# A change to a kernel

A Trainium2 kernel in raw Bass. Each change is traced through the code before it is run; then its result is given, and at the end why.

## The inputs

From the reference program:

~~~python
kernel_name = 'mk_dlrm_tower_d1_rec_r8_ea4f64'
~~~

The reference program's inputs, by name, type and shape:

~~~text
dense_ctx: float32 [1024, 16]
ids: int32 [1024, 32]
tbl_0: float32 [1000, 16]
tbl_1: float32 [12500, 16]
tbl_2: float32 [125000, 16]
tbl_3: float32 [12500, 16]
tbl_4: float32 [125000, 16]
tbl_5: float32 [1250, 16]
tbl_6: float32 [1000, 16]
tbl_7: float32 [1000, 16]
tbl_8: float32 [1250, 16]
tbl_9: float32 [125000, 16]
tbl_10: float32 [1000, 16]
tbl_11: float32 [12500, 16]
tbl_12: float32 [125000, 16]
tbl_13: float32 [125000, 16]
tbl_14: float32 [1000, 16]
tbl_15: float32 [1250, 16]
tbl_16: float32 [125000, 16]
tbl_17: float32 [12500, 16]
tbl_18: float32 [125000, 16]
tbl_19: float32 [12500, 16]
tbl_20: float32 [1000, 16]
tbl_21: float32 [12500, 16]
tbl_22: float32 [125000, 16]
tbl_23: float32 [125000, 16]
tbl_24: float32 [125000, 16]
tbl_25: float32 [1000, 16]
tbl_26: float32 [125000, 16]
tbl_27: float32 [1000, 16]
tbl_28: float32 [1250, 16]
tbl_29: float32 [1000, 16]
tbl_30: float32 [125000, 16]
tbl_31: float32 [12500, 16]
W_top1: float32 [208, 512]
b_top1: float32 [512]
W_top2: float32 [512, 256]
b_top2: float32 [256]
W_top3: float32 [256, 1]
L0_rec_W0: float32 [32, 32, 64]
L0_rec_W1: float32 [32, 64, 64]
L0_rec_W2: float32 [32, 64, 64]
~~~

## The kernel

This version passes the check below. Lines that stand in the diff are not repeated here, as marked.

~~~python
from contextlib import ExitStack
import concourse.bass as bass
from concourse import mybir
F32 = mybir.dt.float32
I32 = mybir.dt.int32
U32 = mybir.dt.uint32
ALU = mybir.AluOpType
RELU = mybir.ActivationFunctionType.Relu
AX_X = mybir.AxisListType.X
B, M, D = 1024, 32, 16
K = 64
# ... lines 12 to 21 stand in the diff
RING = 4
M_BUFS = 3
EDGE = 128
L0_UNITS = 2
PER_ITER = 2 * DVE_UNITS + L0_UNITS
F1, F2 = 512, 256
NCTX = 16
def build(nc, ids, limits, tables, wa, wb, w1, w2, wt1, bt1, wt2, bt2, wt3, dense, out):
    ctx = ExitStack()
    with ctx:
        def sb(name, shape, dt=F32):
            return ctx.enter_context(nc.sbuf_tensor(name, shape, dt))
        def pb(name, shape):
            return ctx.enter_context(nc.psum_tensor(name, shape, F32))
        def sem(name):
            return ctx.enter_context(nc.semaphore(name))
        x0_dram = nc.dram_tensor("x0_scratch", [NP, 2 * M, PAIR], F32).ap()
        ids_sb = sb("ids_sb", [128, NP * GPP], I32)
        lim_sb = sb("lim_sb", [128, 2])
        rows_sb = sb("rows_sb", [128, NP * GPP], U32)
        row_now = [sb(f"row_now{i}", [128, GPP], U32) for i in range(2)]
        gath = [sb(f"gath{i}", [128, GPP, D]) for i in range(2)]
        x_rep = sb("x_rep", [128, PAIR])
        x_rot = sb("x_rot", [128, 4, PAIR])
        x16 = sb("x16", [2 * M, 2, CHUNK])
        m_rep = sb("m_rep", [128, M_BUFS * T, PAIR])
        wa_sb = sb("wa_sb", [128, 5, K])
        wb_sb = sb("wb_sb", [128, 4, K])
        w0_sb = sb("w0_sb", [128, 4, K])
        w_sb = [None, sb("w1_sb", [128, 2, T, K]), sb("w2_sb", [128, 2, T, K])]
        b1_sb = sb("b1_sb", [128, F1 // 128])
        b2_sb = sb("b2_sb", [128, F2 // 128])
        wt3_sb = sb("wt3_sb", [128, F2 // 128])
        state = [sb(f"state{l}", [128, CHUNK]) for l in range(3)]
        z_sb = [sb(f"z{l}_sb", [128, NP, BC]) for l in range(3)]
        xb_pool = [sb(f"xb_pool{l}", [128, PAIR]) for l in range(2)]
        prod = sb("prod", [128, RING, 2, PAIR])
        prod16 = sb("prod16", [2 * M, CHUNK])
        prod_pool = sb("prod_pool", [128, POOL_UNITS, 2, PAIR])
        z01 = x_rot[:, 0, :]
        z2c = x_rot[0:K + NCTX, 1, :]
        wt2_sb = x_rot[:, 2, :].rearrange("p (c f) -> p c f", f=F2)
        wt1a = x_rot[:, 3, 0:F1]
        wt1b = x_rot[0:K + NCTX, 3, F1:2 * F1]
        h1 = prod[:, 0:2, :, :].rearrange("p a b c -> p (a b) c")
        h2 = prod[:, 2, :, :]
        y_sb = prod[0:1, 3, 0, :]
# ... lines 69 to 74 stand in the diff
        w1_in = sem("w1_in")
        w2_in = sem("w2_in")
        top_in = sem("top_in")
        rows_ready = sem("rows_ready")
        w0_summed = sem("w0_summed")
        w0_ready = sem("w0_ready")
        rows_staged = sem("rows_staged")
# ... lines 82 to 87 stand in the diff
        unit_ready = sem("unit_ready")
        unit_used = sem("unit_used")
        p16_ready = sem("p16_ready")
        p16_used = sem("p16_used")
        pool_ready = sem("pool_ready")
        pool_used = sem("pool_used")
        edge_ready = sem("edge_ready")
        rep_ready = sem("rep_ready")
        state_ready = [sem(f"state_ready{l}") for l in range(3)]
        z_ready = [sem(f"z_ready{l}") for l in range(3)]
        xb_ready = [sem(f"xb_ready{l}") for l in range(2)]
        sp_passed = sem("sp_passed")
        pool_passed = sem("pool_passed")
        z_in = [sem(f"z_in{i}") for i in range(2)]
        top_ready = sem("top_ready")
        top_read = sem("top_read")
        h2_ready = sem("h2_ready")
        y_done = sem("y_done")
        y_ready = sem("y_ready")
        out_done = sem("out_done")
        def after(eng, s, count):
            if isinstance(count, int) and count <= 0:
                return
            eng.wait_ge(s, count)
        def apart(eng, mark, s, count):
            eng.wait_ge(s, count)
            if not isinstance(count, int):
                eng.sem_inc(mark, 1)
        def units_before(p):
            if isinstance(p, int) and p == 0:
                return L0_UNITS
            return PER_ITER * p + L0_UNITS - DVE_UNITS - (L0_UNITS if isinstance(p, int) and p == NP else 0)
        def layer2_at(p):
            if isinstance(p, int) and p == NP:
                return 0
            return L0_AT if isinstance(p, int) and p == NP - 1 else L2_AT
        def slot_of(p, par, n):
            if isinstance(p, int):
                return (units_before(p) + n) % RING
            return (PER_ITER * par + L0_UNITS - DVE_UNITS + n) % RING
# ... lines 128 to 144 stand in the diff
            with eng.Fori(first // 2, last // 2) as s:
                for par in range(2):
                    body(2 * s + par, par, s)
            for p in range(last, NP + 1):
                body(p, p % 2, p // 2)
        block = ctx.enter_context(nc.Block())
        @block.sync
        def _(sp):
            sp.dma_start(ids_sb[:, :], ids).then_inc(ids_in, 16)
            sp.dma_start(lim_sb[:, :], limits).then_inc(ids_in, 16)
            sp.dma_start(wa_sb[:, :, :], wa).then_inc(w0_in, 16)
            sp.dma_start(wb_sb[:, :, :], wb).then_inc(w0_in, 16)
# ... lines 157 to 182 stand in the diff
                    dst = m_rep[M * q:M * q + M, first:first + T, :] if isinstance(p, int) else \
                        m_rep[M * q:M * q + M, bass.ds(first, T), :]
# ... lines 185 to 205 stand in the diff
                peeled = isinstance(p, int)
                if not peeled or p + 1 < NP:
                    if not peeled or p > 1:
                        apart(sp, sp_passed, unit_ready, units_before(p))
                        apart(sp, sp_passed, pool_ready, pool_before(p))
                    load_m(p + 1, 1 - par)
                if not peeled or p + 2 < NP:
                    store_x0(p + 2, par, s + 1)
                    apart(sp, sp_passed, unit_ready, units_before(p) + L2_AT)
                    apart(sp, sp_passed, p16_ready, p + 2)
                    load_x(p + 2)
            pairs(sp, body, 2, NP - 2)
            sp.wait_ge(unit_ready, units_before(NP - 2) + L2_AT)
            sp.wait_ge(p16_ready, NP)
            for src, dst in ((wt1[0:2 * K, :], wt1a), (wt1[2 * K:3 * K + NCTX, :], wt1b), (wt2, wt2_sb), (wt3, wt3_sb[:, :]),
                             (bt1, b1_sb[:, :]), (bt2, b2_sb[:, :]), (dense, z2c[K:K + NCTX, :])):
                sp.dma_start(dst, src).then_inc(top_in, 16)
            for half in range(2):
                ps = slice(NP // 2 * half, NP // 2 * half + NP // 2)
                for l, dst in ((0, z01[0:K, :]), (1, z01[K:2 * K, :]), (2, z2c[0:K, :])):
                    sp.wait_ge(z_ready[l], ps.stop)
# ... lines 227 to 233 stand in the diff
        def _(pool):
            pool.wait_ge(rows_ready, 1)
            def stage(p, par):
                if isinstance(p, int):
                    src = rows_sb[:, GPP * p:GPP * p + GPP]
                else:
# ... lines 240 to 256 stand in the diff
                    hi = PAIR - EDGE if u == POOL_UNITS - 1 else PAIR
                    nc.gpsimd.tensor_tensor(
# ... lines 259 to 281 stand in the diff
            dve.wait_ge(ids_in, 32)
            nc.vector.tensor_scalar(rows_sb[:, :], ids_sb[:, :], lim_sb[:, 0:1], lim_sb[:, 1:2],
                                    ALU.min, ALU.add).then_inc(rows_ready, 1)
            dve.wait_ge(w0_in, 32)
            nc.vector.tensor_tensor(w0_sb[:, :, :], wa_sb[:, 0:4, :], wb_sb[:, :, :], ALU.add).then_inc(w0_summed, 1)
            dve.wait_ge(w0_summed, 1)
            nc.vector.tensor_copy(w0_sb[0:M, 0, :], wa_sb[0:M, 0, :]).then_inc(w0_ready, 1)
            def unit(number, slot, in0, in1):
                after(dve, unit_used, number - RING + 1)
# ... lines 291 to 304 stand in the diff
            def sum_d(l, p):
                dve.wait_ge(state_ready[l], p + 1)
                if isinstance(p, int):
                    dst = z_sb[l][:, p, :]
                else:
                    dst = z_sb[l][:, bass.ds(p, 1), :].rearrange("k o b -> k (o b)")
                nc.vector.tensor_reduce(out=dst, in_=state[l][:, :].rearrange("k (b d) -> k b d", d=D),
                                        op=ALU.add, axis=AX_X).then_inc(z_ready[l], 1)
            def edge(p, pool_number):
                after(dve, pool_used, pool_number)
                lo = PAIR - EDGE
                nc.vector.tensor_tensor(prod_pool[:, POOL_UNITS - 1, :, lo:PAIR], m_tiles(p, T - 2, 2, lo, PAIR),
                                        rep[1][:, None, lo:PAIR].to_broadcast([128, 2, EDGE]),
# ... lines 318 to 327 stand in the diff
                    unit(number + u, (slot + u) % RING, m_tiles(p, t, 2), rep[v])
                    if u == ORDER0:
# ... lines 330 to 344 stand in the diff
                    layer(1, p, before, slot_of(p, par, 0), reps_before(p) - 1, sums, pool_before(p))
                if not peeled or p + 1 < NP:
                    layer0(p + 1, before + L0_AT, slot_of(p, par, L0_AT))
                if not peeled or p > 0:
                    at = layer2_at(p)
                    sums = {1: (1, p - 1)}
                    if peeled and p == NP:
                        sums[4] = (2, p - 2)
                    layer(2, p - 1, before + at, slot_of(p, par, at), reps_before(p) + 1, sums,
# ... lines 354 to 382 stand in the diff
                if not peeled or p > 0:
# ... lines 384 to 413 stand in the diff
                    relu_state(2, p - 2, 1 - par)
                if not peeled or 0 < p != NP - 1:
                    act.wait_ge(unit_used, before + layer2_at(p) + DVE_UNITS)
                    relu_state(2, p - 1, par)
            pairs(act, body, 2, NP - 2)
            act.wait_ge(top_in, 7 * 16)
            g = 0
            for half in range(2):
                for mt in range(F1 // 128):
                    act.wait_ge(top_ready, g + 1)
                    nc.scalar.activation(h1[:, mt, CHUNK * half:CHUNK * half + CHUNK], top[g % 4], RELU,
                                         bias=b1_sb[:, mt:mt + 1]).then_inc(top_read, 1)
                    g += 1
            for half in range(2):
                for mt in range(F2 // 128):
                    act.wait_ge(top_ready, g + 1)
# ... lines 430 to 459 stand in the diff
                    if isinstance(u, str):
                        u = int(u[1:])
                        if u == POOL_UNITS - 1:
# ... lines 463 to 492 stand in the diff
            pe.wait_ge(top_in, 7 * 16)
            g = 0
            for half in range(2):
                pe.wait_ge(z_in[half], 6 * 16)
                cols = slice(CHUNK * half, CHUNK * half + CHUNK)
                for mt in range(F1 // 128):
                    f = slice(128 * mt, 128 * mt + 128)
                    after(pe, top_read, g - 3)
                    nc.tensor.matmul(top[g % 4], wt1a[:, f], z01[:, cols], start=True, stop=False)
                    nc.tensor.matmul(top[g % 4], wt1b[:, f], z2c[:, cols], start=False, stop=True).then_inc(top_ready, 1)
                    g += 1
            for half in range(2):
                cols = slice(CHUNK * half, CHUNK * half + CHUNK)
                for mt in range(F2 // 128):
                    pe.wait_ge(top_read, max(g - 3, (half + 1) * (F1 // 128)))
                    for kt in range(F1 // 128):
                        last = nc.tensor.matmul(top[g % 4], wt2_sb[:, kt, 128 * mt:128 * mt + 128], h1[:, kt, cols],
# ... lines 510 to 523 stand in the diff
    from concourse.bass_utils import run_bass_kernel_spmd
    nc = bacc.Bacc("TRN2", target_bir_lowering=False, num_devices=1)
    tbls = [np.asarray(inputs[f"tbl_{f}"]) for f in range(M)]
    sizes = np.array([t.shape[0] for t in tbls])
    firsts = np.concatenate([[0], np.cumsum(sizes)[:-1]])
    h = np.arange(M)
    rot = (h[None, :] + np.arange(17)[:, None]) % M
    w0 = np.asarray(inputs["L0_rec_W0"])
    first_term = w0[h[None, :], rot]
    second_term = w0[rot[:16], h[None, :]]
    def quadrants(a):
        return a.reshape(-1, Q, M, K).transpose(1, 2, 0, 3).reshape(Q * M, -1, K)
    wa = np.zeros((Q * M, 5, K), np.float32)
    wa[:, 0:4] = quadrants(first_term[:16])
    wa[0:2 * M, 4] = np.tile(first_term[16], (2, 1))
    def by_tile(w):
        w = np.asarray(w).reshape(T, Q, 2, M, K).transpose(1, 3, 2, 0, 4)
# ... lines 541 to 547 stand in the diff
        "tables": np.concatenate(tbls, axis=0),
        "wa": wa,
        "wb": quadrants(second_term),
        "w1": by_tile(inputs["L0_rec_W1"]),
        "w2": by_tile(inputs["L0_rec_W2"]),
        "wt1": np.asarray(inputs["W_top1"]),
        "bt1": by_column(inputs["b_top1"], F1 // 128),
        "wt2": np.asarray(inputs["W_top2"]).reshape(F1 // 128, 128, F2).transpose(1, 0, 2),
        "bt2": by_column(inputs["b_top2"], F2 // 128),
        "wt3": by_column(inputs["W_top3"], F2 // 128),
        "dense": np.asarray(inputs["dense_ctx"]).T,
    }
    arrays, aps = {}, []
    for name, a in args.items():
        a = np.ascontiguousarray(a)
        arrays[f"in_{name}"] = a
        aps.append(nc.dram_tensor(f"in_{name}", a.shape, mybir.dt.from_np(a.dtype), kind="ExternalInput").ap())
    aps.append(nc.dram_tensor("out_y", (B, 1), F32, kind="ExternalOutput").ap())
    build(nc, *aps)
    r = run_bass_kernel_spmd(nc, [arrays], core_ids=[0])
    return r.results[0]["out_y"]
~~~

## The check

Each version is built for the chip and then run in the instruction-level simulator with its race detector on. The run must end, and the outputs must be finite and agree with the reference within bounds. A version can fail by a data race, a semaphore race, a deadlock, NaN or inf, wrong values, a read of memory that it has not written, or a refusal by the build. The simulator fills memory that was never written with NaN and refuses most reads of bytes that still belong to an earlier tile. The race detector takes semaphore waits and drains, with what follows from them, as order. Queue order serves between TensorE's matmuls and transposes, except in the row-tile case below; on another engine it does not order a compute instruction's write after an earlier compute instruction's read, whatever the distance. It also counts as data races, when nothing orders them, two engines on one PSUM bank and 32-partition quadrant, reads included; two matmuls from different row tiles of one tiling mode into one bank and quadrant; and two Pool instructions in which different Q7 cores both read or both write the same 16 partitions, the cores being counted from each operand's start partition. A wait on an engine's compute instruction covers its earlier compute instructions. Most reads of SBUF or PSUM bytes last written under another tensor's name are refused, padding included.

## Change 1, to the kernel above

~~~diff
--- before.py
+++ after.py
@@ -12,10 +12,12 @@
 Q = 4
 CHUNK = 512
 PAIR = 2 * CHUNK
+HC = CHUNK // 2
 NP = B * D // PAIR
 BC = CHUNK // D
 GPP = 2 * BC // Q
 HG = GPP // 2
+LEAD = 4
 T = M // Q
 DVE_UNITS = 6
 POOL_UNITS = 2
@@ -69,6 +71,7 @@
         rep = [pb(f"rep{v}", [128, PAIR]) for v in range(2)]
         acc = [[pb("acc0", [128, CHUNK])] * 2, [pb(f"acc1_{i}", [128, CHUNK]) for i in range(2)],
                [pb("acc2", [128, CHUNK])] * 2]
+        acc_first = [acc[0][0], acc[2][0]]
         top = [rep[0][:, 0:CHUNK], rep[0][:, CHUNK:PAIR], rep[1][:, 0:CHUNK], rep[1][:, CHUNK:PAIR]]
         ids_in = sem("ids_in")
         w0_in = sem("w0_in")
@@ -82,6 +85,12 @@
         gathered = [sem(f"gathered{i}") for i in range(2)]
         x0_stored = sem("x0_stored")
         x_first = sem("x_first")
+        gathered_first = sem("gathered_first")
+        stored_first = sem("stored_first")
+        p16_first = sem("p16_first")
+        layer0_first = sem("layer0_first")
+        rep_first = sem("rep_first")
+        xb_first = sem("xb_first")
         m_first = sem("m_first")
         x_in = sem("x_in")
         m_in = [sem(f"m_in{i}") for i in range(2)]
@@ -128,17 +137,26 @@
         def pool_before(p):
             return 0 if isinstance(p, int) and p == 0 else 2 * POOL_UNITS * p - POOL_UNITS
         L0_AT, L2_AT = DVE_UNITS, DVE_UNITS + L0_UNITS
+        FIRST = [(0, 0, 0, 0), (1, 0, 0, 0), (1, 0, 0, 4), (0, 1, 0, 0), (1, 0, 1, 0), (1, 1, 0, 0), (1, 1, 0, 4),
+                 (1, 1, 1, 0)]
+        FIRST_HALF1 = 3
         ORDER0 = T // 2
         assert 2 * PER_ITER % RING == 0
         def reps_before(p):
-            if isinstance(p, int) and p == 0:
-                return 2
-            return 4 * p - (2 if isinstance(p, int) and p == NP else 0)
+            return 4 * p - 2 - (2 if isinstance(p, int) and p == NP else 0)
         def edges_before(p):
-            return pool_before(p) // POOL_UNITS if isinstance(p, int) else 2 * p - 1
+            return 2 * p - 2
         def m_tiles(p, t, n, lo=0, hi=PAIR):
             first = p % M_BUFS * T + t
             return m_rep[:, first:first + n, lo:hi] if isinstance(p, int) else m_rep[:, bass.ds(first, n), lo:hi]
+        def halves(tiles):
+            return tiles.rearrange("p t (s c) -> p (t s) c", c=CHUNK)
+        def chunk_of(p, ap, a):
+            if isinstance(p, int) and p == 0:
+                return ap.rearrange("p (h a c) -> p a h c", h=2, a=2)[:, a]
+            return ap[:, CHUNK * a:CHUNK * a + CHUNK]
+        def in_chunk(p, ap):
+            return ap.rearrange("p (h c) -> p h c", h=2) if isinstance(p, int) and p == 0 else ap
         def pairs(eng, body, first, last):
             for p in range(first):
                 body(p, p % 2, p // 2)
@@ -157,26 +175,22 @@
             sp.dma_start(w_sb[1][:, :, :, :], w1).then_inc(w1_in, 16)
             sp.dma_start(w_sb[2][:, :, :, :], w2).then_inc(w2_in, 16)
             def store_x0(p, par, s):
-                apart(sp, sp_passed, gathered[par], 16 * GPP * (s + 1))
+                apart(sp, sp_passed, gathered[par], 16 * GPP * (s + 1) - (0 if par else 16 * HG))
                 for q in range(Q):
                     dst = x0_dram[p, :, PAIR // Q * q:PAIR // Q * (q + 1)].rearrange("(again m) c -> m again c", again=2)
                     src = gath[par][M * q:M * q + M, :, :].rearrange("m g d -> m (g d)")
                     sp.dma_start(dst, src[:, None, :].to_broadcast([M, 2, PAIR // Q])).then_inc(x0_stored, 16)
                 apart(sp, sp_passed, x0_stored, 64 * (p + 1))
-            def load_rotated(p, q, first, tiles, signal):
-                rows = x0_dram[p, q + Q * first:q + Q * first + 1, :]
-                src = bass.AP(rows.tensor, rows.offset, [[PAIR, M], [Q * PAIR, tiles], [1, PAIR]])
-                sp.dma_start(x_rot[M * q:M * q + M, first:first + tiles, :], src).then_inc(signal, 16)
-            def load_16(p, a):
-                rows = x0_dram[p, 0:1, CHUNK * a:CHUNK * a + CHUNK]
-                src = bass.AP(rows.tensor, rows.offset, [[PAIR, M], [M // 2 * PAIR, 2], [1, CHUNK]])
-                sp.dma_start(x16[M * a:M * a + M, :, :], src).then_inc(x_in, 16)
             def load_x(p):
                 for q in range(Q):
                     sp.dma_start(x_rep[M * q:M * q + M, :], x0_dram[p, 0:M, :]).then_inc(x_in, 16)
-                    load_rotated(p, q, 0, T // 2, x_in)
+                    rows = x0_dram[p, q:q + 1, :]
+                    src = bass.AP(rows.tensor, rows.offset, [[PAIR, M], [Q * PAIR, T // 2], [1, PAIR]])
+                    sp.dma_start(x_rot[M * q:M * q + M, :, :], src).then_inc(x_in, 16)
                 for a in range(2):
-                    load_16(p, a)
+                    rows = x0_dram[p, 0:1, CHUNK * a:CHUNK * a + CHUNK]
+                    src = bass.AP(rows.tensor, rows.offset, [[PAIR, M], [M // 2 * PAIR, 2], [1, CHUNK]])
+                    sp.dma_start(x16[M * a:M * a + M, :, :], src).then_inc(x_in, 16)
             def load_m(p, par):
                 for q in range(Q):
                     first = p % M_BUFS * T
@@ -185,21 +199,31 @@
                     rows = x0_dram[p, q:q + 1, :]
                     src = bass.AP(rows.tensor, rows.offset, [[0, M], [Q * PAIR, T], [1, PAIR]])
                     sp.dma_start(dst, src).then_inc(m_in[par], 16)
-            store_x0(0, 0, 0)
-            for q in range(Q):
-                sp.dma_start(x_rep[M * q:M * q + M, :], x0_dram[0, 0:M, :]).then_inc(x_first, 16)
-                load_rotated(0, q, 0, 2, x_first)
-            for q in range(Q):
-                load_rotated(0, q, 2, 2, x_in)
-            for a in range(2):
-                load_16(0, a)
-            for t, signal in ((0, m_first), (T // 2, m_in[0])):
+            for h, stored, x_sem, m_sem in ((0, stored_first, x_first, m_first), (1, x0_stored, x_in, m_in[0])):
+                cols = slice(CHUNK * h, CHUNK * h + CHUNK)
+                sp.wait_ge(gathered[0] if h else gathered_first, 16 * HG)
                 for q in range(Q):
-                    rows = x0_dram[0, Q * t + q:Q * t + q + 1, :]
-                    src = bass.AP(rows.tensor, rows.offset, [[0, M], [Q * PAIR, T // 2], [1, PAIR]])
-                    sp.dma_start(m_rep[M * q:M * q + M, t:t + T // 2, :], src).then_inc(signal, 16)
+                    run = CHUNK // Q
+                    dst = x0_dram[0, :, CHUNK * h + run * q:CHUNK * h + run * q + run]
+                    src = gath[0][M * q:M * q + M, HG * h:HG * h + HG, :].rearrange("m g d -> m (g d)")
+                    sp.dma_start(dst.rearrange("(again m) c -> m again c", again=2),
+                                 src[:, None, :].to_broadcast([M, 2, run])).then_inc(stored, 16)
+                sp.wait_ge(stored, 64)
+                for q in range(Q):
+                    sp.dma_start(x_rep[M * q:M * q + M, cols], x0_dram[0, 0:M, cols]).then_inc(x_sem, 16)
+                    rows = x0_dram[0, q:q + 1, cols]
+                    src = bass.AP(rows.tensor, rows.offset, [[PAIR, M], [Q * PAIR, T // 2], [1, CHUNK]])
+                    sp.dma_start(x_rot[M * q:M * q + M, :, cols], src).then_inc(x_sem, 16)
+                for a in range(2):
+                    rows = x0_dram[0, 0:1, CHUNK * h + HC * a:CHUNK * h + HC * a + HC]
+                    src = bass.AP(rows.tensor, rows.offset, [[PAIR, M], [M // 2 * PAIR, 2], [1, HC]])
+                    sp.dma_start(x16[M * a:M * a + M, :, HC * h:HC * h + HC], src).then_inc(x_sem, 16)
+                for q in range(Q):
+                    rows = x0_dram[0, q:q + 1, cols]
+                    src = bass.AP(rows.tensor, rows.offset, [[0, M], [Q * PAIR, T], [1, CHUNK]])
+                    sp.dma_start(m_rep[M * q:M * q + M, 0:T, cols], src).then_inc(m_sem, 16)
             store_x0(1, 1, 0)
-            sp.wait_ge(unit_ready, L0_UNITS)
+            sp.wait_ge(unit_ready, FIRST_HALF1 + 1)
             sp.wait_ge(p16_ready, 1)
             load_x(1)
             def body(p, par, s):
@@ -227,7 +251,7 @@
                     v = dst.rearrange("k (p a b) -> k p a b", a=2, b=BC)
                     for a in range(2):
                         sp.dma_start(v[:, ps, a, :], z_sb[l][K * a:K * a + K, ps, :]).then_inc(z_in[half], 16)
-            sp.wait_ge(y_ready, 2)
+            sp.wait_ge(y_ready, Q)
             sp.dma_start(out.rearrange("b one -> one b"), y_sb).then_inc(out_done, 16)
             sp.wait_ge(out_done, 16)
         @block.gpsimd
@@ -240,17 +264,36 @@
                     src = rows_sb[:, bass.ds(p * GPP, GPP)]
                 nc.gpsimd.tensor_copy(row_now[par][:, :], src).then_inc(rows_staged, 1)
                 apart(pool, pool_passed, rows_staged, p + 1)
-            def gather(par, first, count):
+            def gather(par, first, count, signal=None):
                 for g in range(first, first + count):
                     pool.indirect_dma_start(
                         out=gath[par][:, g, :], out_offset=None, in_=tables,
                         in_offset=bass.IndirectOffsetOnAxis(ap=row_now[par][:, g:g + 1], axis=0),
-                    ).then_inc(gathered[par], 16)
-            for p in range(2):
-                stage(p, p)
-                gather(p, 0, GPP)
+                    ).then_inc(signal or gathered[par], 16)
+            stage(0, 0)
+            gather(0, 0, HG, gathered_first)
+            gather(0, HG, HG)
+            stage(1, 1)
+            gather(1, 0, GPP)
+            def first_product(h):
+                pool.wait_ge(m_in[0] if h else m_first, 64)
+                pool.wait_ge(xb_first, h + 1)
+                cols = slice(CHUNK * h, CHUNK * h + CHUNK)
+                nc.gpsimd.tensor_tensor(
+                    halves(prod_pool[:, h]), m_rep[:, T // 2:T, cols],
+                    xb_pool[0][:, None, cols].to_broadcast([128, T // 2, CHUNK]), ALU.mult,
+                ).then_inc(pool_ready, 1)
+            first_product(0)
+            pool.wait_ge(x0_stored, 64)
+            stage(2, 0)
+            gather(0, 0, HG // 2)
+            first_product(1)
+            gather(0, HG // 2, GPP - HG // 2)
+            pool.wait_ge(x0_stored, 128)
+            stage(3, 1)
+            gather(1, 0, LEAD)
             def products(l, p, number):
-                apart(pool, pool_passed, xb_ready[l - 1], p + 1)
+                apart(pool, pool_passed, xb_ready[l - 1], p if l == 1 else p + 1)
                 for u in range(POOL_UNITS):
                     if not isinstance(number, int) or number + u - POOL_UNITS + 1 > 0:
                         apart(pool, pool_passed, pool_used, number + u - POOL_UNITS + 1)
@@ -259,23 +302,22 @@
                         prod_pool[:, u, :, 0:hi], m_tiles(p, T - 2 * POOL_UNITS + 2 * u, 2, 0, hi),
                         xb_pool[l - 1][:, None, 0:hi].to_broadcast([128, 2, hi]), ALU.mult,
                     ).then_inc(pool_ready, 1)
-            pool.wait_ge(x0_stored, 64)
-            stage(2, 0)
-            gather(0, 0, HG)
             def body(p, par, s):
                 peeled = isinstance(p, int)
+                if peeled and p == 0:
+                    return
                 if not peeled or p < NP:
                     apart(pool, pool_passed, m_in[par], 64 * (s + 1))
                     products(1, p, pool_before(p))
                 if not peeled or p + 2 < NP:
-                    done = HG // 2 if peeled and p == 1 else HG
-                    gather(par, done, GPP - done)
-                if not peeled or p > 0:
-                    products(2, p - 1, pool_before(p) + (POOL_UNITS if not peeled or p < NP else 0))
+                    gather(par, LEAD, HG)
+                products(2, p - 1, pool_before(p) + (POOL_UNITS if not peeled or p < NP else 0))
+                if not peeled or p + 2 < NP:
+                    gather(par, LEAD + HG, GPP - HG - LEAD)
                 if not peeled or p + 3 < NP:
                     pool.wait_ge(x0_stored, 64 * (p + 2))
                     stage(p + 3, 1 - par)
-                    gather(1 - par, 0, HG // 2 if peeled and p == 0 else HG)
+                    gather(1 - par, 0, LEAD)
             pairs(pool, body, 2, NP - 4)
         @block.vector
         def _(dve):
@@ -291,14 +333,8 @@
                 nc.vector.tensor_tensor(prod[:, slot, :, :], in0, in1[:, None, :].to_broadcast([128, 2, PAIR]),
                                         ALU.mult).then_inc(unit_ready, 1)
             def layer0(p, number, slot):
-                first = isinstance(p, int) and p == 0
-                if first:
-                    dve.wait_ge(x_first, 128)
-                else:
-                    dve.wait_ge(x_in, 160 * p + 96)
+                dve.wait_ge(x_in, 160 * (p + 1))
                 for u in range(L0_UNITS):
-                    if first and u == 1:
-                        dve.wait_ge(x_in, 96)
                     unit(number + u, (slot + u) % RING, x_rot[:, 2 * u:2 * u + 2, :], x_rep)
                 after(dve, p16_used, p)
                 nc.vector.tensor_tensor(prod16[:, :], x16[:, 0, :], x16[:, 1, :], ALU.mult).then_inc(p16_ready, 1)
@@ -318,10 +354,7 @@
                                         ALU.mult).then_inc(edge_ready, 1)
             def layer(l, p, number, slot, reps, sums, pool_number):
                 dve.wait_ge(rep_ready, reps)
-                first_load = l == 1 and isinstance(p, int) and p == 0
                 for u in range(DVE_UNITS):
-                    if first_load and u == T // 4:
-                        dve.wait_ge(m_in[0], 64)
                     if u == ORDER0:
                         dve.wait_ge(rep_ready, reps + 1)
                     v, t = divmod(2 * u, T)
@@ -330,15 +363,31 @@
                         edge(p, pool_number)
                     if u in sums:
                         sum_d(*sums[u])
-            layer0(0, 0, 0)
+            for n, (l, h, v, t) in enumerate(FIRST):
+                cols = slice(CHUNK * h, CHUNK * h + CHUNK)
+                if l == 0:
+                    dve.wait_ge(x_in if h else x_first, 160)
+                    in0, in1 = x_rot[:, :, cols], x_rep[:, cols]
+                else:
+                    dve.wait_ge(m_in[0] if h else m_first, 64)
+                    dve.wait_ge(rep_first, 2 * h + v + 1)
+                    in0, in1 = m_rep[:, t:t + T // 2, cols], rep[v][:, cols]
+                after(dve, unit_used, n - RING + 1)
+                nc.vector.tensor_tensor(halves(prod[:, n % RING]), in0,
+                                        in1[:, None, :].to_broadcast([128, T // 2, CHUNK]),
+                                        ALU.mult).then_inc(unit_ready, 1)
+                if l == 0:
+                    half = slice(HC * h, HC * h + HC)
+                    nc.vector.tensor_tensor(prod16[:, half], x16[:, 0, half], x16[:, 1, half],
+                                            ALU.mult).then_inc(p16_ready if h else p16_first, 1)
+            sum_d(0, 0)
             def body(p, par, s):
                 peeled = isinstance(p, int)
                 before = units_before(p)
-                if not peeled or p < NP:
-                    if peeled and p == 0:
-                        dve.wait_ge(m_first, 64)
-                    else:
-                        dve.wait_ge(m_in[par], 64 * (s + 1))
+                if peeled and p == 0:
+                    pass
+                elif not peeled or p < NP:
+                    dve.wait_ge(m_in[par], 64 * (s + 1))
                     sums = {2: (0, p)}
                     if not peeled or p > 1:
                         sums[3] = (2, p - 2)
@@ -354,29 +403,43 @@
                           pool_before(p) + (POOL_UNITS if not peeled or p < NP else 0))
             pairs(dve, body, 2, NP - 2)
             sum_d(2, NP - 1)
+            dve.wait_ge(top_ready, 2 * (F1 + F2) // 128 + 1)
+            for j in range(2, Q):
+                nc.vector.tensor_copy(y_sb[:, B // Q * j:B // Q * j + B // Q],
+                                      top[0][M * j:M * j + 1, 0:B // Q]).then_inc(y_ready, 1)
         @block.scalar
         def _(act):
             def relu_state(l, p, par):
                 after(act, z_ready[l], p)
                 nc.scalar.activation(state[l][:, :], acc[l][par][:, :], RELU).then_inc(state_ready[l], 1)
-            def order0(l, par):
+            def order0(l, p, par):
                 for a in range(2):
                     for c in range(2):
-                        last = nc.scalar.activation(rep[0][K * c:K * c + K, CHUNK * a:CHUNK * a + CHUNK],
-                                                    acc[l][par][K * a:K * a + K, :], RELU)
+                        last = nc.scalar.activation(chunk_of(p, rep[0][K * c:K * c + K, :], a),
+                                                    in_chunk(p, acc[l][par][K * a:K * a + K, :]), RELU)
                 last.then_inc(rep_ready, 1)
-            def order1(l, par, dst):
+            def order1(l, p, par, dst):
                 for a in range(2):
                     for q in range(Q):
                         h = K * a + M * ((q + 1) % 2)
-                        last = nc.scalar.activation(dst[M * q:M * q + M, CHUNK * a:CHUNK * a + CHUNK],
-                                                    acc[l][par][h:h + M, :], RELU)
+                        last = nc.scalar.activation(chunk_of(p, dst[M * q:M * q + M, :], a),
+                                                    in_chunk(p, acc[l][par][h:h + M, :]), RELU)
                 return last
-            act.wait_ge(p16_used, 1)
-            order0(0, 0)
-            order1(0, 0, xb_pool[0]).then_inc(xb_ready[0], 1)
-            order1(0, 0, rep[1]).then_inc(rep_ready, 1)
-            relu_state(0, 0, 0)
+            for h in range(2):
+                act.wait_ge(p16_used if h else layer0_first, 1)
+                src = slice(HC * h, HC * h + HC)
+                for v, dst, signal in ((0, rep[0], rep_first), (1, rep[1], rep_first), (1, xb_pool[0], xb_first)):
+                    for a in range(2):
+                        cols = slice(CHUNK * h + HC * a, CHUNK * h + HC * a + HC)
+                        rows = K if v == 0 else M
+                        for c in range(128 // rows):
+                            k = K * a + (0 if v == 0 else M * ((c + 1) % 2))
+                            last = nc.scalar.activation(dst[rows * c:rows * c + rows, cols],
+                                                        acc_first[h][k:k + rows, src], RELU)
+                    last.then_inc(signal, 1)
+            for h in range(2):
+                last = nc.scalar.activation(state[0][:, HC * h:HC * h + HC], acc_first[h][:, HC * h:HC * h + HC], RELU)
+            last.then_inc(state_ready[0], 1)
             def body(p, par, s):
                 peeled = isinstance(p, int)
                 before = units_before(p)
@@ -384,30 +447,29 @@
                     act.wait_ge(unit_used, (units_before(p - 1) if peeled else before - PER_ITER) + DVE_UNITS)
                     if not peeled or p > 1:
                         act.wait_ge(pool_ready, pool_before(p))
-                    order1(1, 1 - par, xb_pool[1]).then_inc(xb_ready[1], 1)
+                    order1(1, p - 1, 1 - par, xb_pool[1]).then_inc(xb_ready[1], 1)
                     made = before - DVE_UNITS if peeled and p == NP else before
                     act.wait_ge(unit_ready, made + ORDER0)
-                    order0(1, 1 - par)
+                    order0(1, p - 1, 1 - par)
                     act.wait_ge(edge_ready, edges_before(p) + (0 if peeled and p == NP else 1))
                     act.wait_ge(unit_ready, made + DVE_UNITS)
-                    order1(1, 1 - par, rep[1]).then_inc(rep_ready, 1)
+                    order1(1, p - 1, 1 - par, rep[1]).then_inc(rep_ready, 1)
                     relu_state(1, p - 1, 1 - par)
                 if not peeled or p + 1 < NP:
                     act.wait_ge(p16_used, p + 2)
                     if peeled and p == 0:
                         act.wait_ge(unit_ready, before + DVE_UNITS)
-                        act.wait_ge(edge_ready, 1)
-                        order0(0, par)
+                        order0(0, p + 1, par)
                         act.wait_ge(pool_ready, POOL_UNITS)
-                        order1(0, par, xb_pool[0]).then_inc(xb_ready[0], 1)
+                        order1(0, p + 1, par, xb_pool[0]).then_inc(xb_ready[0], 1)
                     else:
                         act.wait_ge(pool_ready, pool_before(p) + POOL_UNITS)
-                        order1(0, par, xb_pool[0]).then_inc(xb_ready[0], 1)
+                        order1(0, p + 1, par, xb_pool[0]).then_inc(xb_ready[0], 1)
                         act.wait_ge(unit_ready, before + L2_AT + ORDER0)
-                        order0(0, par)
+                        order0(0, p + 1, par)
                         act.wait_ge(edge_ready, edges_before(p) + 2)
                         act.wait_ge(unit_ready, before + L2_AT + DVE_UNITS)
-                    order1(0, par, rep[1]).then_inc(rep_ready, 1)
+                    order1(0, p + 1, par, rep[1]).then_inc(rep_ready, 1)
                     relu_state(0, p + 1, par)
                 if peeled and p == NP:
                     act.wait_ge(unit_used, before)
@@ -430,30 +492,30 @@
                     nc.scalar.activation(h2[:, mt, CHUNK * half:CHUNK * half + CHUNK], top[g % 4], RELU,
                                          bias=b2_sb[:, mt:mt + 1]).then_inc(top_read, 1)
                     g += 1
-            for half in range(2):
-                act.wait_ge(top_ready, g + 1)
-                nc.scalar.copy(y_sb[:, CHUNK * half:CHUNK * half + CHUNK], top[g % 4][0:1, :]).then_inc(y_ready, 1)
-                g += 1
+            act.wait_ge(top_ready, g + 1)
+            for j in range(2):
+                nc.scalar.copy(y_sb[:, B // Q * j:B // Q * j + B // Q],
+                               top[0][M * j:M * j + 1, 0:B // Q]).then_inc(y_ready, 1)
         @block.tensor
         def _(pe):
-            def add_tiles(bank, tiles, ws, start, stop):
+            def add_tiles(p, bank, tiles, ws, start, stop):
                 for i, w in enumerate(ws):
                     for a in range(2):
                         last = nc.tensor.matmul(bank[K * a:K * a + K, :], w,
-                                                tiles[i][:, CHUNK * a:CHUNK * a + CHUNK],
+                                                chunk_of(p, tiles[i], a),
                                                 start=start and i == 0, stop=stop and i == len(ws) - 1)
                 return last
             def layer0(p, number, slot):
                 for u in range(L0_UNITS):
                     pe.wait_ge(unit_ready, number + u + 1)
-                    add_tiles(acc[0][0], [prod[:, (slot + u) % RING, i, :] for i in range(2)],
+                    add_tiles(p, acc[0][0], [prod[:, (slot + u) % RING, i, :] for i in range(2)],
                               [w0_sb[:, 2 * u + i, :] for i in range(2)], u == 0, False).then_inc(unit_used, 1)
                 pe.wait_ge(p16_ready, p + 1)
                 for a in range(2):
                     last = nc.tensor.matmul(acc[0][0][K * a:K * a + K, :], wa_sb[M * a:M * a + M, 4, :],
                                             prod16[M * a:M * a + M, :], start=False, stop=True)
                 last.then_inc(p16_used, 1)
-            def layer(l, bank, number, slot, pool_number, edges):
+            def layer(l, p, bank, number, slot, pool_number, edges):
                 order = [0, 1, 2, 3, "p0", 4, "p1", 5]
                 for k, u in enumerate(order):
                     first, final = k == 0, k == len(order) - 1
@@ -463,30 +525,56 @@
                             pe.wait_ge(edge_ready, edges)
                         pe.wait_ge(pool_ready, pool_number + u + 1)
                         t = T - 2 * POOL_UNITS + 2 * u
-                        add_tiles(bank, [prod_pool[:, u, i, :] for i in range(2)],
+                        add_tiles(p, bank, [prod_pool[:, u, i, :] for i in range(2)],
                                   [w_sb[l][:, 1, t + i, :] for i in range(2)], first, final).then_inc(pool_used, 1)
                     else:
                         v, t = divmod(2 * u, T)
                         pe.wait_ge(unit_ready, number + u + 1)
-                        add_tiles(bank, [prod[:, (slot + u) % RING, i, :] for i in range(2)],
+                        add_tiles(p, bank, [prod[:, (slot + u) % RING, i, :] for i in range(2)],
                                   [w_sb[l][:, v, t + i, :] for i in range(2)], first, final).then_inc(unit_used, 1)
             pe.wait_ge(w0_ready, 1)
-            layer0(0, 0, 0)
             pe.wait_ge(w1_in, 16)
             pe.wait_ge(w2_in, 16)
+            def add_half(bank, h, tiles, ws, start, stop):
+                for i, w in enumerate(ws):
+                    for a in range(2):
+                        last = nc.tensor.matmul(bank[K * a:K * a + K, HC * h:HC * h + HC], w,
+                                                tiles[:, i, HC * a:HC * a + HC],
+                                                start=start and i == 0, stop=stop and i == len(ws) - 1)
+                return last
+            def first_pool(h, stop):
+                pe.wait_ge(pool_ready, h + 1)
+                add_half(acc[1][0], h, halves(prod_pool[:, h]), [w_sb[1][:, 1, T // 2 + i, :] for i in range(T // 2)],
+                         False, stop).then_inc(pool_used, 1)
+            for n, (l, h, v, t) in enumerate(FIRST):
+                if n == len(FIRST) - 1:
+                    first_pool(1, False)
+                pe.wait_ge(unit_ready, n + 1)
+                ws = [(w_sb[l][:, v, t + i, :] if l else w0_sb[:, i, :]) for i in range(T // 2)]
+                add_half(acc[1][0] if l else acc_first[h], h, halves(prod[:, n % RING]), ws, (v, t) == (0, 0),
+                         n == len(FIRST) - 1).then_inc(unit_used, 1)
+                if l == 0:
+                    pe.wait_ge(p16_ready if h else p16_first, 1)
+                    for a in range(2):
+                        last = nc.tensor.matmul(acc_first[h][K * a:K * a + K, HC * h:HC * h + HC],
+                                                wa_sb[M * a:M * a + M, 4, :],
+                                                prod16[M * a:M * a + M, HC * h:HC * h + HC], start=False, stop=True)
+                    last.then_inc(p16_used if h else layer0_first, 1)
+                elif (h, v) == (0, 1):
+                    first_pool(0, True)
             def body(p, par, s):
                 peeled = isinstance(p, int)
                 before = units_before(p)
-                if not peeled or p < NP:
+                if not peeled or 0 < p < NP:
                     after(pe, state_ready[1], p - 1)
-                    layer(1, acc[1][par], before, slot_of(p, par, 0), pool_before(p), edges_before(p) + 1)
+                    layer(1, p, acc[1][par], before, slot_of(p, par, 0), pool_before(p), edges_before(p) + 1)
                 if not peeled or p + 1 < NP:
                     pe.wait_ge(state_ready[0], p + 1)
                     layer0(p + 1, before + L0_AT, slot_of(p, par, L0_AT))
                 if not peeled or p > 0:
                     after(pe, state_ready[2], p - 1)
                     at = layer2_at(p)
-                    layer(2, acc[2][0], before + at, slot_of(p, par, at),
+                    layer(2, p - 1, acc[2][0], before + at, slot_of(p, par, at),
                           pool_before(p) + (POOL_UNITS if not peeled or p < NP else 0),
                           edges_before(p) + (2 if not peeled or p < NP else 1))
             pairs(pe, body, 2, NP - 2)
@@ -510,14 +598,13 @@
                                                 start=kt == 0, stop=kt == F1 // 128 - 1)
                     last.then_inc(top_ready, 1)
                     g += 1
-            for half in range(2):
-                cols = slice(CHUNK * half, CHUNK * half + CHUNK)
-                pe.wait_ge(top_read, 2 * (F1 // 128) + (half + 1) * (F2 // 128))
-                for kt in range(F2 // 128):
-                    last = nc.tensor.matmul(top[g % 4][0:1, :], wt3_sb[:, kt:kt + 1], h2[:, kt, cols],
+            pe.wait_ge(top_read, g)
+            for kt in range(F2 // 128):
+                for j in range(Q):
+                    last = nc.tensor.matmul(top[0][M * j:M * j + 1, 0:B // Q], wt3_sb[:, kt:kt + 1],
+                                            h2[:, kt, B // Q * j:B // Q * j + B // Q],
                                             start=kt == 0, stop=kt == F2 // 128 - 1)
-                last.then_inc(top_ready, 1)
-                g += 1
+            last.then_inc(top_ready, 1)
 def kernel(**inputs):
     import numpy as np
     import concourse.bacc as bacc
@@ -541,7 +628,11 @@
         return np.stack([w[q][:, [q % 2, 1 - q % 2]] for q in range(Q)]).reshape(128, 2, T, K)
     def by_column(v, n):
         return np.asarray(v).reshape(n, 128).T
-    ids = np.asarray(inputs["ids"]).reshape(NP, Q, GPP, M).transpose(1, 3, 0, 2).reshape(128, -1)
+    ids = np.asarray(inputs["ids"])
+    first = ids[:2 * BC].reshape(2, 2, 2, HG, M)
+    rest = ids.reshape(NP, Q, GPP, M)[1:]
+    ids = np.concatenate([first.transpose(0, 2, 4, 1, 3).reshape(128, 1, GPP),
+                          rest.transpose(1, 3, 0, 2).reshape(128, NP - 1, GPP)], 1).reshape(128, -1)
     args = {
         "ids": ids,
         "limits": np.tile(np.stack([sizes - 1, firsts], 1).astype(np.float32), (Q, 1)),
~~~

### Trace

1. Hunks, in order.
 - Constants: HC=256, HG=8, LEAD=4; from the rest NP=16, GPP=16, T=8, PER_ITER=14.
 - PSUM: `acc_first` names acc0 and acc2; no new bank. Six new semaphores.
 - `FIRST` (8 half-width units), new `reps_before` and `edges_before`, and helpers `halves`, `chunk_of`, `in_chunk`.
 - SP: pair 0 is stored and loaded in two 512-column halves; `store_x0` gets an offset for par 0; the y wait becomes Q.
 - Pool: new prologue, `first_product`, gathers split at LEAD, body(0) empty.
 - DVE: FIRST loop, `sum_d(0, 0)`, last y copies. ACT: first-pair writes to rep and xb_pool[0], state[0], chunked views, y copies.
 - PE: `add_half`, `first_pool`, FIRST loop, the last matmuls in four quadrants. Host: ids of pair 0 permuted.

2. Does the permutation of pair 0 hold to the end? `reshape(2, 2, 2, HG, M)` gives batch = 32·i0+16·i1+8·i2+g, and `transpose(0, 2, 4, 1, 3)` gives q=2·i0+i2 and slot 8·i1+g. The store writes column 512h+128q+16g, so column = 512h+256a+128·i2+16g with a=i0, h=i1. `add_half` reads `HC * a` and writes rows 64a, columns 256h. sum_d therefore puts the sample at a, 16h+8·i2+g, and the z view "k (p a b)" with b=32 reads it as 32a+16h+8·i2+g. That is the batch number, so dense, z and y agree.

3. Load contents. x16 for half h comes from columns 512h+256a into 256h, which matches the accumulator layout. The largest rotated row is 3+12+31=46 and the largest x16 row is 47, below 64. The loads of half h read only `cols`, stored before `sp.wait_ge(stored, 64)`.

4. Are the unit counts kept? FIRST makes units 0..7; units_before(0)+L0_AT=8 and slot_of(0,0,6)=0, and units_before(1)=10. The ring: n=4 waits unit_used≥1, n=7 waits ≥4, unit 8 waits ≥5. DVE and PE run FIRST in the same order. The DVE units cover v=0 tiles 0..7 and v=1 tiles 0..3, Pool covers v=1 tiles 4..7, for both halves.

5. Do two groups in acc1_0 spoil each other's written bits? Half 0 is n=1, 2, 4 and `first_pool(0, True)`, all issued before n=5, whose start clears bits but not data. Half 1 is n=5, 6, first_pool(1), n=7, with no further start. The Trainium skill's PSUM page says `first_mm` clears bits, not data, over bank and quadrants, so half 0's finished sums stay. The a=0 and a=1 starts touch different quadrants.

6. acc2 holds layer 0 of half 1. Could layer(2,0) overwrite it before ACT has read it, since `after(pe, state_ready[2], 0)` emits nothing? PE's body(0) waits `state_ready[0], 1`, and that increment follows ACT's reads of both acc_first banks. That closes it. Columns 256:512 of acc0 are unread until layer0(1) writes all 512.

7. rep banks: ACT writes rep columns 512h.., which is bank h of each rep. rep_first goes 1,2 for half 0 and 3,4 for half 1; DVE waits 2h+v+1. So DVE reads bank 0 while ACT writes bank 1, never the same one. ACT's body(0) overwrites rep[0] after `unit_ready` 8, which covers all FIRST reads. The removed edge wait has no edge left to protect, as pair 0's layer 1 Pool products are full width.

8. rep_ready: body(0) makes 1,2; layer(1,1) waits reps_before(1)-1=1, then 2; layer(2,0) waits 3,4. At p=15, layer 1 waits 57,58; at NP, reps_before=60 and the wait is 61, with 62 made in all. Edges: layer(1,1) is edge 1 = 2·1-2+1, layer(2,0) edge 2; at NP, PE waits 31, the last edge.

9. Pool: xb_ready[0] is now first incremented for pair 1, and `p if l == 1` gives 1. pool_before(1)=2 matches two first products; u=0 waits pool_used 1, u=1 waits 2. The edge of layer(1,1) waits pool_used 2, covering Pool's old full-width write and PE's read.

10. Gathers: gathered_first gets 128, gathered[0] gets 128, then 4+12 gathers for pair 2 bring 384; store_x0(2) waits 512-128=384. Pair 3: 4, then 8, then 16-8-4=4, total 16, wait 512. Reuse of gath[0] and row_now[0] waits x0_stored 64. The half-0 stores were completed through `stored_first` before SP issued the half-1 stores, so all reads are covered. stage(3,1) waits 128.

11. Can a wait be met by the wrong increments? x_in: half 1 gives 160, and load_x(1) follows `unit_ready` 4 and p16_ready 1, after DVE passed its wait; layer0(1) waits 320. m_in[0] rises again only in SP's body(1), after unit_ready 10 and gathered[0] 384. The latter needs gathers that Pool issues after first_product(1), so both 64-waits are past. x0_stored rises past 64 only after SP's own wait.

12. Deadlock? Pool's first_product(0) needs only half 0: SP, DVE n=0, PE, ACT. SP's store of pair 1 needs gathers issued before it. SP's wait for 384 needs first_product(1), hence ACT's half 1, hence PE n=3. PE reaches n=3 through n=1,2, which need rep_first 1. `sum_d(0, 0)` needs state_ready[0], made after p16_used 1. No cycle.

13. Views of pair 0 in layer 2: `chunk_of` yields [*, 2, 256] with a step of 512. ACT's out and `in_chunk` input have equal shapes. The write crosses two banks of rep[0] after waits that free both (unit_ready 14). The matmul takes a [128,2,256] moving operand for a [64,512] output: 512 elements either way, one output bank. Whether the builder wants equal dimensions is not shown; the hardware form takes steps and counts.

14. Tail: g=12, so PE waits top_read 12 before reusing top[0]. Outputs start at partitions 0,32,64,96, which the Trainium skill's TensorE page allows as column tiles; each quadrant has its own start. top_ready reaches 13; ACT waits 13 and DVE waits 2·768//128+1=13. ACT reads quadrants 0,1 and DVE 2,3, so one bank is shared without one quadrant. The y_sb ranges are disjoint, slot 3 is no longer read by PE, and y_ready reaches 4=Q.

15. Is prod16 safe by halves? DVE's write for pair 1 waits p16_used 1, and PE's earlier half-0 matmuls precede that increment on the same engine.

16. No fault follows from the printed lines. The riskiest new access is the reuse of acc2, closed by `pe.wait_ge(state_ready[0], p + 1)`. What remains is builder acceptance of the two-run moving operand and of the output at partition 96. The forecast is a pass.

Verdict before the run: it passes the check (chance of passing: 83 in 100).

### Result

The version passed the check.

## Why change 1 passed

A near version failed with a semaphore race:

~~~text
SemaphoreRace: SP (I-59) waits for semaphore $109 gathered0 >= 128, which can be met by Pool (I-436) (incremented it to 16), Pool (I-439) (incremented it to 32), Pool (I-442) (incremented it to 48), Pool (I-445) (incremented it to 64), Pool (I-448) (incremented it to 80), Pool (I-451) (incremented it to 96), Pool (I-454) (incremented it to 112), Pool (I-457) (incremented it to 128) and also by Pool (I-460) (incremented it to 144), Pool (I-463) (incremented it to 160), Pool (I-466) (incremented it to 176), Pool (I-469) (incremented it to 192), Pool (I-472) (incremented it to 208), Pool (I-475) (incremented it to 224), Pool (I-478) (incremented it to 240), Pool (I-481) (incremented it to 256): [cut]
~~~

From that version to this one (the hunks that bear on the fault; 3 others are left out):

~~~diff
--- before.py
+++ after.py
@@ -85,4 +86,5 @@
         x0_stored = sem("x0_stored")
         x_first = sem("x_first")
+        gathered_first = sem("gathered_first")
         stored_first = sem("stored_first")
         p16_first = sem("p16_first")
@@ -174,5 +176,5 @@
             sp.dma_start(w_sb[2][:, :, :, :], w2).then_inc(w2_in, 16)
             def store_x0(p, par, s):
-                apart(sp, sp_passed, gathered[par], 16 * GPP * (s + 1))
+                apart(sp, sp_passed, gathered[par], 16 * GPP * (s + 1) - (0 if par else 16 * HG))
                 for q in range(Q):
                     dst = x0_dram[p, :, PAIR // Q * q:PAIR // Q * (q + 1)].rearrange("(again m) c -> m again c", again=2)
@@ -200,5 +202,5 @@
             for h, stored, x_sem, m_sem in ((0, stored_first, x_first, m_first), (1, x0_stored, x_in, m_in[0])):
                 cols = slice(CHUNK * h, CHUNK * h + CHUNK)
-                sp.wait_ge(gathered[0], 16 * HG * (h + 1))
+                sp.wait_ge(gathered[0] if h else gathered_first, 16 * HG)
                 for q in range(Q):
                     run = CHUNK // Q
@@ -263,13 +265,15 @@
                 nc.gpsimd.tensor_copy(row_now[par][:, :], src).then_inc(rows_staged, 1)
                 apart(pool, pool_passed, rows_staged, p + 1)
-            def gather(par, first, count):
+            def gather(par, first, count, signal=None):
                 for g in range(first, first + count):
                     pool.indirect_dma_start(
                         out=gath[par][:, g, :], out_offset=None, in_=tables,
                         in_offset=bass.IndirectOffsetOnAxis(ap=row_now[par][:, g:g + 1], axis=0),
-                    ).then_inc(gathered[par], 16)
-            for p in range(2):
-                stage(p, p)
-                gather(p, 0, GPP)
+                    ).then_inc(signal or gathered[par], 16)
+            stage(0, 0)
+            gather(0, 0, HG, gathered_first)
+            gather(0, HG, HG)
+            stage(1, 1)
+            gather(1, 0, GPP)
             def first_product(h):
                 pool.wait_ge(m_in[0] if h else m_first, 64)
~~~

The place most easily broken is SP's first store, which must read `gath[0]` after the first HG = 8 gathers have landed. In the near version all 16 pair-0 gathers incremented `gathered[0]`, and SP waited for `16 * HG * (h + 1)`, first 128. The message lists gathers bringing the count to 128 and others bringing it to 256 as able to meet `gathered0 >= 128`. The rule comes from the message and from the Trainium skill's DMA page: with DMAs in flight on one semaphore, a later DMA's engine completions can fill a count meant for an earlier one.

`gather(0, 0, HG, gathered_first)` and `sp.wait_ge(gathered[0] if h else gathered_first, 16 * HG)` separate the halves. Each wait for 128 now has exactly eight possible gathers. Further gathers on `gathered[0]` follow Pool's `pool.wait_ge(x0_stored, 64)`, and SP issues those stores only after its `gathered[0]` wait has passed. The missing 128 is subtracted in `store_x0`: for pair 2, 512 - 128 = 384, and the semaphore receives 8 + 16 = 24 gathers, also 384. On a chip the near version could store rows that had not landed (not run).

The trace in hindsight. The forecast was right. Step 10 decided most of it: 128 on `gathered_first`, 128 then 384 on `gathered[0]`, and later gathers held by `x0_stored`. Step 11 asked whether wrong increments could meet a wait, but tested `x_in`, `m_in[0]` and `x0_stored`. It did not ask this of the two half waits on the gathers, nor say why a new semaphore was needed, so the real risk was closed by step 10's counts, not by argument. The pass settles builder acceptance of the two-run moving operand and of the output at partition 96, left open in steps 13 and 16. Step 13 rested on a guess about the builder.

To carry over. When one batch of DMAs is split so that a consumer starts after the first part, check that no later DMA increments the semaphore of the partial wait unless that increment is ordered after the wait or after the increments the wait counts, and recount every later total on the old semaphore.
